# A change to a kernel

A Trainium2 kernel in raw Bass. Each change is traced through the code before it is run; then its result is given, and at the end why.

## The inputs

From the reference program:

~~~python
kernel_name = 'mk_gnn_resnorm_d2_gnn_r32_5546b2'
~~~

The reference program's inputs, by name, type and shape:

~~~text
x: float32 [3125, 128]
src: int32 [53125]
dst: int32 [53125]
edge_type_8: int32 [53125]
L0_gnn_W_w: float32 [8, 128, 128]
L0_gnn_W_al: float32 [8, 128, 128]
L0_gnn_W_ar: float32 [8, 128, 128]
L0_gnn_W_res: float32 [128, 128]
L0_gnn_b_res: float32 [128]
L1_gnn_W1: float32 [128, 128]
L1_gnn_b1: float32 [128]
L1_gnn_g1: float32 [128]
L1_gnn_be1: float32 [128]
L1_gnn_W2: float32 [128, 128]
L1_gnn_b2: float32 [128]
L1_gnn_g2: float32 [128]
L1_gnn_be2: float32 [128]
L1_gnn_W3: float32 [128, 128]
L1_gnn_b3: float32 [128]
~~~

## The kernel

This version passes the check below. Parts that the changes do not touch are left out, as marked.

~~~python
import concourse.bass as bass
from concourse import mybir
from contextlib import ExitStack, contextmanager
import numpy as np
F32 = mybir.dt.float32
F16 = mybir.dt.float16
I32 = mybir.dt.int32
ALU = mybir.AluOpType
ACT = mybir.ActivationFunctionType
AX = mybir.AxisListType
P = 128
N = 3125
F = 128
E = 53125
T = 8
EPS = 1e-5
NB = (N + P - 1) // P
LAST = N - (NB - 1) * P
NPAD = NB * P
KT = (E + P - 1) // P
KG = KT + NB + 1
EB = 4
ER = KT // EB
EW = EB * P
ETAIL = E - (ER - 1) * EW
CH = 448
NCH = 7
DW = NCH * CH
NOWHERE = 4095
RING = 4
ROUNDS = (NB - 1) // RING
TB = E // N
MARGIN = 5
GW = 16
GB = P // GW
NG = DW // GW
GH = NG // 2
GR = 32
GROWS = 12
GE = GR * GROWS
GT = GE // P
KW = NB * GW
CROWS = (KT * P + GE) // GR
NTHR = 9
GCODE = 1 << 16
KCODE = 1 << 7
PAD_EDGE = (NOWHERE // GW) * GCODE
TR = 3
TROUNDS = (NB - 1) // TR
BATCH = [(0, 5), (5, 9), (9, 13), (13, 17)]
OHS = 6
AHS = 4
# ... lines 53 to 74 left out
def window_masks():
    gb = (np.arange(ER) * EW * N) // (E * GW) - 3
    g = np.arange(NG + 1)
    m = np.zeros((ER, NTHR + 1, NG + 1), np.float16)
    for k in range(NTHR):
        m[:, k] = g[None] == (gb + k)[:, None]
    m[:, NTHR] = g[None] >= (gb + NTHR)[:, None]
    return m.reshape(ER, -1)
class Chain:
    def __init__(self, eng, sem):
        self.eng, self.sem, self.n, self.at = eng, sem, 0, 0
    def step(self, ins):
        self.n += 1
        ins.then_inc(self.sem, 1)
        self.eng.wait_ge(self.sem, self.at + self.n)
    @contextmanager
    def rounds(self, first, last, per):
        n0 = self.n
        with self.eng.Fori(first, last) as i:
            self.at = (i - first) * per if first else i * per
            yield i
        assert self.n - n0 == per, (self.n - n0, per)
        self.n = n0 + (last - first) * per
        self.at = 0
def build(nc, x, src, dst, etype, W_w, W_res, b_res, W1, b1, g1, be1, W2, b2, g2, be2, W3, b3, const, masks, out):
    ctx = ExitStack()
    with ctx:
        def sb(name, shape, dt):
            return ctx.enter_context(nc.sbuf_tensor(name, shape, dt))
        def sem(name):
            return ctx.enter_context(nc.semaphore(name))
        table = nc.dram_tensor("node_table", (NPAD, T * 2 * F), F16, kind="Internal").ap()
        table_rows = table.rearrange("n (t f) -> (n t) f", f=2 * F)
        res_dram = nc.dram_tensor("residual_rows", (NPAD, F), F32, kind="Internal").ap()
        y_dram = nc.dram_tensor("y_rows", (NPAD, F), F32, kind="Internal").ap()
        dis_dram = nc.dram_tensor("degree_roots", (NB, P), F32, kind="Internal").ap()
        x1_dram = nc.dram_tensor("x1_rows", (NPAD, F), F32, kind="Internal").ap()
        packed = nc.dram_tensor("packed_edges", (CROWS, GR), I32, kind="Internal").ap()
# ... lines 113 to 129 left out
        vall = sb("vall", [P, 8], F32)
        flag = sb("flag", [P, 1], I32)
        valid = sb("valid", [P, 1], F32)
        bst = sb("bst", [P, 8, 6], F32)
# ... lines 134 to 138 left out
        U = sb("U", [P, 8 * F], F32)
        def u(a, n=1):
            return U[:, a * F:(a + n) * F]
        w1t, w2t, w3t, w4t, xs1, hbr, ob1, hb1 = (u(a) for a in range(8))
        R = sb("R", [P, 6400], F32)
        S = R[:, 0:NPAD]
# ... lines 145 to 151 left out
        A = sb("A", [P, NB, DW], F16)
        Aflat = A[:, :, :].rearrange("p s d -> p (s d)")
        taken = [0]
        def early(n, dt=F32, parts=P):
            a = taken[0]
            taken[0] += n
            assert taken[0] * 2 <= NB * DW
            return Aflat[0:parts, 2 * a:2 * (a + n)].bitcast(dt)
# ... lines 160 to 198 left out
        acc = ctx.enter_context(nc.psum_tensor("acc", [P, NCH, 512], F32))
        pst = ctx.enter_context(nc.psum_tensor("pst", [P, 4, P], F32))
# ... lines 201 to 219 left out
        s_vsum = sem("s_vsum")
        s_flag = sem("s_flag")
        s_bnd = sem("s_bnd")
        s_bnp = sem("s_bnp")
# ... lines 224 to 231 left out
        s_vq = sem("s_vq")
        s_pass = sem("s_pass")
        block = ctx.enter_context(nc.Block())
        def blk(c):
            return bass.ds(c * P, P)
        def over_blocks(eng, body):
            with eng.Fori(0, ROUNDS) as i:
                for b in range(RING):
                    body(i * RING + b, i, b)
            body(NB - 1, ROUNDS, 0)
        def rounds_of(b):
            return ROUNDS + (b == 0)
        def table_stored(b):
            return 16 * (TROUNDS + (b == 0)) + 16
        def chunk(c):
            return bass.ds(c * CH, CH)
        def unsorted(eng):
            eng.wait_ge(s_flag, 1)
            return eng.value_load(flag[0:1, 0:1], min_val=0, max_val=1)
        g_et = sem("g_et")
        g_col = sem("g_col")
        g_rl = sem("g_rl")
        g_rt = sem("g_rt")
        g_rh = sem("g_rh")
        g_rm = sem("g_rm")
        g_ro = sem("g_ro")
# ... lines 258 to 267 left out
        g_blk = sem("g_blk")
        g_blk2 = sem("g_blk2")
        g_used = sem("g_used")
        g_res = [sem(f"g_res{b}") for b in range(RING)]
# ... lines 272 to 288 left out
        def agg_pool(pool, q):
            name, k = stages[q]
            rows = table_rows if name == "l0" else y_dram
            with pool.Fori(0, k // 2) as i:
                for b in range(2):
                    pool.wait_ge(g_isl, base_g[q] + i * 2 + b + 1)
                    pool.wait_ge(g_mm, base_mm[q] + i * 2 + b + 1)
                    pool.sem_inc(s_pass, 1)
                    pool.indirect_dma_start(out=(gath16 if name == "l0" else gath)[:, b, :], out_offset=None, in_=rows[:, :],
                                            in_offset=bass.IndirectOffsetOnAxis(ap=islot[:, b:b + 1], axis=0)
                                            ).then_inc(g_ga[b], 16)
        def agg_dve(dve, q):
            name, k = stages[q]
            def tiles(i):
                for b in range(2):
                    if name != "deg":
                        if base_g[q] or not isinstance(i, int):
                            dve.wait_ge(g_ga[b], 16 * (base_g[q] // 2) + i * 16)
                        col = row_col if name == "l0" else src_col
                        nc.vector.tensor_copy(islot[:, b:b + 1], col[:, bass.ds(i * 2 + b, 1)]).then_inc(g_isl, 1)
                    dve.wait_ge(g_mm, base_mm[q] + i * 2 + b + 1)
                    nc.vector.tensor_scalar((onehot16 if name == "l0" else onehot)[:, b, :], iota, dst_col[:, bass.ds(i * 2 + b, 1)], None,
                                            ALU.is_equal).then_inc(g_oh, 1)
# ... lines 312 to 337 left out
        def agg_done(eng, q):
            eng.wait_ge(g_mm, base_mm[q] + 2 + stages[q][1])
# ... lines 340 to 342 left out
            def residual(first, l0):
                def body(c, i, b):
                    sp.wait_ge(g_used, first + c + 1)
                    rows = LAST if isinstance(c, int) else P
                    if l0:
                        sp.dma_start(xs[0:rows, b, :], x[bass.ds(c * P, rows), :]).then_inc(g_res[b], 16)
                        sp.dma_start(rs[:, b, :], res_dram[blk(c), :]).then_inc(g_res[b], 16)
                    else:
                        sp.dma_start(xs[:, b, :], x1_dram[blk(c), :]).then_inc(g_res[b], 16)
                return body
            def result(stage, dram):
                def body(c, i, b):
                    sp.wait_ge(g_blk, NB * stage + c + 1)
                    rows = LAST if dram is out and isinstance(c, int) else P
                    sp.dma_start(dram[bass.ds(c * P, rows), :], ob[0:rows, b, :]).then_inc(g_st[b], 16)
                return body
            sp.sem_inc(g_rs, 16)
            def residual_rows(c):
                rows = LAST if isinstance(c, int) else P
                sp.wait_ge(g_rt, c + 1)
                sp.dma_start(xs[0:rows, 0, :], x[bass.ds(c * P, rows), :]).then_inc(g_rl, 16)
                sp.wait_ge(g_ro, c + 2)
                sp.dma_start(res_dram[blk(c), :], rs[:, 0, :]).then_inc(g_rs, 16)
# ... lines 366 to 378 left out
                def both(c, i, b):
                    load(c, i, b)
                    put(c, i, b)
# ... lines 382 to 409 left out
            def copy_block(stage, func, bias=None, scale=None):
                def body(c, i, b):
                    act.wait_ge(g_tr, NB * stage + c + 1)
                    act.sem_inc(s_pass, 1)
                    kw = {} if bias is None else dict(bias=bias, scale=scale)
                    nc.scalar.activation(hb[:, b, :], gS[:, blk(c)], func, **kw).then_inc(g_hb, 1)
                return body
            def dis_block(c, i, b):
                act.wait_ge(g_tr, c + 1)
                act.sem_inc(s_pass, 1)
                nc.scalar.copy(hb[:, b, :], gB[:, blk(c)]).then_inc(g_hb, 1)
# ... lines 421 to 428 left out
            def l0_block(c, i, b):
                first(c, i, b)
                act.wait_ge(g_exp, c * 2 + 1)
                nc.scalar.activation(w2t, w1t, ACT.Exp).then_inc(g_exp, 1)
                act.wait_ge(g_var, c * 2 + 1)
                nc.scalar.activation(sd[:, 0:1], mv[:, 0, 1:2], ACT.Sqrt, bias=eps[:], scale=1.0).then_inc(g_var, 1)
                act.wait_ge(g_tr2, c + 1)
                act.sem_inc(s_pass, 1)
                nc.scalar.copy(gS[:, blk(c)], pst[:, 2 + b % 2, :]).then_inc(g_back, 1)
# ... lines 438 to 443 left out
                    body = copy_block(2 + j, ACT.Copy)
                elif j < 3:
                    act.wait_ge(g_bn, j)
                    body = copy_block(2 + j, ACT.Relu, gs[:, 1:2], gs[:, 0:1])
                else:
                    body = copy_block(2 + j, ACT.Relu, cols[:, 6:7], 1.0)
                act.wait_ge(g_tr, RING + NB * (2 + j))
                over_blocks(act, body)
                if j < 2:
                    for c in range(NCH):
                        act.wait_ge(g_drain, NCH * (2 + j) + c + 1)
                        nc.scalar.activation(gS[:, chunk(c)], gS[:, chunk(c)], ACT.Identity,
                                             bias=cols[:, 3 * j:3 * j + 1], scale=1.0).then_inc(g_bias, 1)
                    act.wait_ge(g_var, nvar + 1)
                    nc.scalar.activation(sd[:, 0:1], mv[:, 0, 1:2], ACT.Sqrt, bias=eps[:], scale=1.0).then_inc(g_var, 1)
                    nvar += 2
                else:
                    act.wait_ge(g_drain, NCH * (3 + j))
            first = copy_block(6, ACT.Identity, cols[:, 6:7], 1.0)
            def fin_block(c, i, b):
                first(c, i, b)
                act.wait_ge(g_var, nvar + c * 2 + 1)
                nc.scalar.activation(sd[:, 0:1], mv[:, 0, 1:2], ACT.Sqrt, bias=eps[:], scale=1.0).then_inc(g_var, 1)
            act.wait_ge(g_tr, RING + NB * 6)
            over_blocks(act, fin_block)
        def general_dve(dve):
            vq = Chain(dve, g_vq)
            dve.sem_inc(g_used, RING)
            dve.sem_inc(g_blk2, 1)
            dve.wait_ge(g_et, 1)
            for j, col in enumerate((src_col, dst_col)):
                v = nc.vector.tensor_copy(col[:, 0:KT].rearrange("q (p b) -> q b p", b=EB),
                                          acc[:, j, 0:KT].rearrange("q (b p) -> q b p", b=EB))
            v.then_inc(g_col, 1)
            dve.wait_ge(g_const, 1)
            agg_dve(dve, 0)
            dve.wait_ge(g_drain, NCH)
            nc.vector.reciprocal(gB, gB).then_inc(g_dis, 1)
            def dis_block(c, i, b):
                dve.wait_ge(g_tr, RING + c + 1)
                nc.vector.tensor_copy(disC[:, bass.ds(c, 1)], pst[:, b % 2, 0:1]).then_inc(g_blk2, 1)
            over_blocks(dve, dis_block)
            agg_dve(dve, 1)
            def norm(c, nv):
                vq.step(nc.vector.bn_stats(bst[:, 0, :], w3t))
                dve.sem_inc(s_pass, 1)
                nc.vector.bn_aggr(mv[:, 0, :], bst[:, 0, :]).then_inc(g_var, 1)
                dve.wait_ge(g_var, nv + c * 2 + 2)
                vq.step(nc.vector.reciprocal(sd[:, 1:2], sd[:, 0:1]))
            def write_out(c, b, stored, nblk):
                dve.wait_ge(g_st[b], stored)
                nc.vector.tensor_scalar(ob[:, b, :], w3t, mv[:, 0, 0:1], sd[:, 1:2], ALU.subtract,
                                        ALU.mult).then_inc(g_blk, 1)
                dve.wait_ge(g_blk, nblk + c + 1)
            def l0_block(c, i, b):
                dve.wait_ge(g_tr, RING + NB + c + 1)
                dve.wait_ge(g_res[b], 32 * i + 32)
                vq.step(nc.vector.tensor_tensor(w4t, pst[:, b % 2, :], rs[:, b, :], ALU.add))
                nc.vector.tensor_scalar(w1t, w4t, 0.0, None, ALU.min).then_inc(g_exp, 1)
                vq.step(nc.vector.scalar_tensor_tensor(w3t, w4t, 0.0, xs[:, b, :], ALU.max, ALU.add))
                dve.sem_inc(g_used, 1)
                dve.wait_ge(g_exp, c * 2 + 2)
                vq.step(nc.vector.scalar_tensor_tensor(w3t, w2t, -1.0, w3t, ALU.add, ALU.add))
                norm(c, 0)
                write_out(c, b, 16 * i + 16, 0)
            with vq.rounds(0, ROUNDS, RING * 5) as i:
                for b in range(RING):
                    l0_block(i * RING + b, i, b)
            l0_block(NB - 1, ROUNDS, 0)
            nvar = 2 * NB
            for j in range(4):
                def y_block(c, i, b):
                    dve.wait_ge(g_tr, RING + NB * (2 + j) + c + 1)
                    dve.wait_ge(g_st[b], 16 * ((j + 1) * rounds_of(b) + i) + 16)
                    nc.vector.tensor_scalar(ob[:, b, :], pst[:, b % 2, :], disC[:, bass.ds(c, 1)], None,
                                            ALU.mult).then_inc(g_blk, 1)
                over_blocks(dve, y_block)
                agg_dve(dve, 2 + j)
                agg_done(dve, 2 + j)
                for c in range(NCH):
                    nc.vector.tensor_tensor(gS[:, chunk(c)], acc[:, c, 0:CH], gB[:, chunk(c)],
                                            ALU.mult).then_inc(g_drain, 1)
                if j < 2:
                    for c in range(NCH):
                        dve.wait_ge(g_bias, NCH * j + c + 1)
                        w = min(N, (c + 1) * CH) - c * CH
                        v = nc.vector.bn_stats(bst[:, c, :], gS[:, c * CH:c * CH + w])
                    vq.step(v)
                    nc.vector.bn_aggr(mv[:, 0, :], bst[:, 0:NCH, :].rearrange("p c s -> p (c s)")).then_inc(g_var, 1)
                    dve.wait_ge(g_var, nvar + 2)
                    nvar += 2
                    batch_norm(vq, j).then_inc(g_bn, 1)
            def fin_block(c, i, b):
                dve.wait_ge(g_tr, RING + NB * 6 + c + 1)
                dve.wait_ge(g_res[b], 32 * rounds_of(b) + 16 * i + 16)
                vq.step(nc.vector.tensor_tensor(w3t, pst[:, b % 2, :], xs[:, b, :], ALU.add))
                dve.sem_inc(g_used, 1)
                norm(c, nvar)
                write_out(c, b, 16 * (5 * rounds_of(b) + i) + 16, NB * 5)
            with vq.rounds(0, ROUNDS, RING * 3) as i:
                for b in range(RING):
                    fin_block(i * RING + b, i, b)
            fin_block(NB - 1, ROUNDS, 0)
        def general_pe(pe):
            pe.wait_ge(s_w1, 16 * 12)
            pe.sem_inc(g_rt, 1)
            with pe.Fori(0, NB) as c:
                pe.wait_ge(g_rl, 16 * c + 16)
                pe.wait_ge(g_ro, c + 1)
                nc.tensor.transpose(pst[:, 0, :], xs[:, 0, :], ident[:]).then_inc(g_rt, 1)
                pe.wait_ge(g_rh, c + 1)
                nc.tensor.matmul(pst[:, 1, :], hb[:, 0, :], Wres[:], start=True, stop=False)
                nc.tensor.matmul(pst[:, 1, :], ones[0:1, :], bres[:], start=False, stop=True).then_inc(g_rm, 1)
            pe.wait_ge(g_ro, NB + 1)
            for j in range(2):
                for b in range(EB):
                    m = nc.tensor.transpose(acc[:, j, b * ER:(b + 1) * ER], e_f[0:ER, j, b * P:(b + 1) * P],
                                            ident[0:ER, 0:ER])
            m.then_inc(g_et, 1)
            pe.wait_ge(g_col, 1)
            pe.wait_ge(g_const, 1)
            agg_pe(pe, 0)
            pe.sem_inc(g_tr, RING)
            def dis_block(c, i, b):
                pe.wait_ge(g_hb, c + 1)
                pe.wait_ge(g_blk2, c + 1)
                nc.tensor.transpose(pst[:, b % 2, :], hb[:, b, :], ident[:]).then_inc(g_tr, 1)
            over_blocks(pe, dis_block)
            pe.wait_ge(g_blk2, NB + 1)
            agg_pe(pe, 1)
            def l0_block(c, i, b):
                pe.wait_ge(g_hb, NB + c + 1)
                nc.tensor.transpose(pst[:, b % 2, :], hb[:, b, :], ident[:]).then_inc(g_tr, 1)
                pe.wait_ge(g_blk, c + 1)
                nc.tensor.transpose(pst[:, 2 + b % 2, :], ob[:, b, :], ident[:]).then_inc(g_tr2, 1)
            over_blocks(pe, l0_block)
            pe.wait_ge(g_back, NB)
            for j in range(4):
                def y_block(c, i, b):
                    pe.wait_ge(g_hb, NB * (2 + j) + c + 1)
                    pe.wait_ge(g_blk, NB * (j + 1) + c)
                    nc.tensor.matmul(pst[:, b % 2, :], hb[:, b, :], Wc[:, min(j, 2), :], start=True,
                                     stop=True).then_inc(g_tr, 1)
                over_blocks(pe, y_block)
                agg_pe(pe, 2 + j)
            def fin_block(c, i, b):
                pe.wait_ge(g_hb, NB * 6 + c + 1)
                pe.wait_ge(g_blk, NB * 5 + c)
                nc.tensor.transpose(pst[:, b % 2, :], hb[:, b, :], ident[:]).then_inc(g_tr, 1)
            over_blocks(pe, fin_block)
        def batch_norm(vq, j):
            vq.step(nc.vector.reciprocal(sd[:, 1:2], sd[:, 0:1]))
            vq.step(nc.vector.tensor_tensor(gs[:, 0:1], sd[:, 1:2], cols[:, 3 * j + 1:3 * j + 2], ALU.mult))
            vq.step(nc.vector.tensor_tensor(sd[:, 1:2], mv[:, 0, 0:1], gs[:, 0:1], ALU.mult))
            return nc.vector.tensor_tensor(gs[:, 1:2], cols[:, 3 * j + 2:3 * j + 3], sd[:, 1:2], ALU.subtract)
        def power_scale(vq, rows, at, n, times=None):
            b = small[:, 12:12 + n]
            vq.step(nc.vector.reduce_max(b, rows, axis=AX.X))
            if times is not None:
                vq.step(nc.vector.tensor_scalar(b, b, times, None, ALU.mult))
            vq.step(nc.vector.tensor_scalar(b, b, 1e-30, None, ALU.max))
            vq.step(nc.vector.tensor_scalar(b.bitcast(I32), b.bitcast(I32), 0x7F800000, None, ALU.bitwise_and))
            vq.step(nc.vector.tensor_scalar(scl[:, 8 + at:8 + at + n], b, 2.0 ** -14, None, ALU.mult))
            vq.step(nc.vector.reciprocal(scl[:, at:at + n], scl[:, 8 + at:8 + at + n]))
        k_start = sem("k_start")
        k_ix = sem("k_ix")
        k_ld = [sem(f"k_ld{q}") for q in range(4)]
        k_oh = sem("k_oh")
        k_pt = sem("k_pt")
        k_ao = sem("k_ao")
        k_pa = sem("k_pa")
        k_pg = sem("k_pg")
        k_av = sem("k_av")
        k_acc = sem("k_acc")
        k_ldm = sem("k_ldm")
        k_rt = sem("k_rt")
        k_rh = sem("k_rh")
        k_rm = sem("k_rm")
        k_ro = sem("k_ro")
        k_z = sem("k_z")
        k_ex = sem("k_ex")
        k_var = sem("k_var")
        k_sq = sem("k_sq")
        k_ob = sem("k_ob")
        k_x1s = sem("k_x1s")
        k_tx = sem("k_tx")
        k_hbx = sem("k_hbx")
        k_y = sem("k_y")
        k_yh = sem("k_yh")
        k_yl = sem("k_yl")
        k_dt = sem("k_dt")
        k_dr = sem("k_dr")
        k_ds = sem("k_ds")
        k_db = sem("k_db")
        k_js = sem("k_js")
        k_jd = sem("k_jd")
        k_jh = sem("k_jh")
        k_jf = sem("k_jf")
        k_dcc = sem("k_dcc")
        k_ch = sem("k_ch")
        k_se = sem("k_se")
        k_bv = sem("k_bv")
        k_bs = sem("k_bs")
        k_bn = sem("k_bn")
        k_mx = sem("k_mx")
        k_x1l = sem("k_x1l")
        k_fa = sem("k_fa")
        k_ft = sem("k_ft")
        k_fv = sem("k_fv")
        k_fs = sem("k_fs")
        k_fm = sem("k_fm")
# ... lines 655 to 658 left out
        HALF = MARGIN
        L0B = 7 - 1
        NGR = (NB + 3) // 4
        NJ = 1 + (NB - 1) // 4
        first_in = U[:, 512:512 + F]
        def group_in(k):
            return U[:, k * F:(k + 1) * F]
# ... lines 666 to 674 left out
        def batches(last):
            return BATCH[:2] if last else BATCH
        def tiles_of(last, q):
            a, e = batches(last)[q]
            return a, min(e, KT - TB * (NB - 1)) if last else e
        def over_rounds(eng, body):
            body(0, True, False)
            with eng.Fori(1, NB - 1) as j:
                body(j, False, False)
            body(NB - 1, False, True)
        def bank_of(j):
            return j % 2
        def bank(b):
            return b if isinstance(b, int) else bass.ds(b, 1)
        def quick_pool(pool):
            pool.wait_ge(s_idx, 1)
            def gathers(j, first, last):
                for q in range(len(batches(last))):
                    pool.wait_ge(k_ix, 4 * j + q + 1)
                    if not first:
                        pool.wait_ge(k_pt, TB * (j - 1) + BATCH[q][1])
                    pool.sem_inc(s_pass, 1)
                    a, e = tiles_of(last, q)
                    for i in range(a, e):
                        pool.indirect_dma_start(out=ghl[:, i, 0:2 * F], out_offset=None, in_=table_rows[:, :],
                                                in_offset=bass.IndirectOffsetOnAxis(ap=islot_q[:, i:i + 1], axis=0)
                                                ).then_inc(k_ld[q], 16)
# ... lines 702 to 706 left out
            def load(m):
                if not isinstance(m, int) or m:
                    sp.wait_ge(k_z, m)
                rows = LAST if isinstance(m, int) and m == NB - 1 else P
                sp.dma_start(xs1[0:rows], x[bass.ds(m * P, rows), :]).then_inc(k_ldm, 16)
            def store(m):
                sp.wait_ge(k_ob, m + 1)
                sp.dma_start(x1_dram[blk(m), :], ob1).then_inc(k_x1s, 16)
# ... lines 715 to 738 left out
        def quick_act(act):
# ... lines 740 to 745 left out
            def finish_exp(m):
                act.wait_ge(k_z, m + 1)
                nc.scalar.activation(w2t, w1t, ACT.Exp).then_inc(k_ex, 1)
            def finish_roots(m):
                act.wait_ge(k_var, m + 1)
                nc.scalar.activation(sd[:, 0:1], mv[:, 0, 1:2], ACT.Sqrt, bias=eps[:], scale=1.0)
                nc.scalar.activation(sd[:, 1:2], small[:, 20:21], ACT.Sqrt).then_inc(k_sq, 1)
            def finish_turn(m):
                act.wait_ge(k_tx, m + 1)
                nc.scalar.copy(hb1, acc[:, 4, 0:F]).then_inc(k_hbx, 1)
            def residual(m):
                act.wait_ge(k_rt, m + 1)
                nc.scalar.copy(hbr, pst[:, 0, :]).then_inc(k_rh, 1)
            def residual_out(m):
                act.wait_ge(k_rm, m + 1)
                nc.scalar.copy(rs1[:], pst[:, 1, :]).then_inc(k_ro, 1)
            def finish_y(m):
                act.wait_ge(k_y, m + 1)
                act.sem_inc(s_pass, 1)
                nc.scalar.activation(Yhl[:, bass.ds(m, 1), 0:F], acc[:, 5:6, 0:F], ACT.Copy,
                                     scale=dcc[:, bass.ds(m, 1)]).then_inc(k_yh, 1)
            def work(j, first, last):
                n = len(batches(last))
                for q in range(n):
# ... lines 770 to 782 left out
                    if not first and not last and q == 1:
                        finish_exp(j - 1)
                    if not first and q == min(2, n - 1):
                        finish_roots(j - 1)
                    if q == 2:
# ... lines 788 to 806 left out
                def apply(g, cols_in, operand):
                    bias, scale = (gs[:, 1:2], gs[:, 0:1]) if q < 3 else (cols[:, 6:7], 1.0)
                    nc.scalar.activation(operand, S[:, cols_in], ACT.Relu, bias=bias, scale=scale).then_inc(k_js, 1)
                def high(g, blocks):
                    act.wait_ge(k_jd, NJ * (q - 1) + g + 1)
                    act.sem_inc(s_pass, 1)
                    for k, n in enumerate(blocks):
                        v = nc.scalar.activation(Yhl[:, bass.ds(n, 1), 0:F], pst[:, k:k + 1, :], ACT.Copy,
                                                 scale=dcc[:, bass.ds(n, 1)])
                    v.then_inc(k_jh, 1)
                def four(g):
                    return [4 * g - 3 + k for k in range(4)]
# ... lines 819 to 833 left out
            def roots(g):
                w = min(4, NB - 4 * g)
                act.wait_ge(k_fv, g + 1)
                nc.scalar.activation(sdf[:, g % 4, 0:w], mvf[:, g % 4, 0:w, 1], ACT.Sqrt, bias=eps[:],
                                     scale=1.0).then_inc(k_fs, 1)
            def outputs(g):
                w = min(4, NB - 4 * g)
                act.wait_ge(k_fm, g + 1)
                if g >= 2:
                    act.wait_ge(k_out[g % 2], 16 * (g // 2))
                for k in range(w):
                    v = nc.scalar.activation(of[:, g % 2, k * F:(k + 1) * F], wf[:, g % 4, k * F:(k + 1) * F],
                                             ACT.Identity, bias=nshift[:, g % 4, k:k + 1], scale=sdf[:, g % 4, k:k + 1])
                v.then_inc(k_fo, 1)
            def with_bias(g):
                w = min(512, NPAD - 512 * g)
                act.wait_ge(k_se, NCH * 3 + min(NCH, (512 * g + w + CH - 1) // CH))
                if g >= 2:
                    act.wait_ge(k_ft, g - 1)
                nc.scalar.activation(U[:, (g % 2) * 512:(g % 2) * 512 + w], S[:, 512 * g:512 * g + w], ACT.Identity,
                                     bias=cols[:, 6:7], scale=1.0).then_inc(k_fa, 1)
# ... lines 855 to 865 left out
        def quick_dve(dve, vq):
# ... lines 867 to 870 left out
            def finish_z(m, bk):
                dve.wait_ge(k_acc, m + 1)
                dve.wait_ge(k_ro, m + 1)
                stt(w4t, acc[:, bank(bk), 0:F], scl[:, 8:9], rs1[:], ALU.mult, ALU.add)
                vq.step(nc.vector.tensor_scalar(small[:, 20:21], acc[:, bank(bk), F:F + 1], 1.0, None, ALU.add))
                stt(w3t, w4t, 0.0, xs1, ALU.max, ALU.add)
                nc.vector.tensor_scalar(w1t, w4t, 0.0, None, ALU.min).then_inc(k_z, 1)
            def finish_stats(m):
                dve.wait_ge(k_ex, m + 1)
                vq.step(stt(w3t, w2t, -1.0, w3t, ALU.add, ALU.add))
                vq.step(nc.vector.bn_stats(bst[:, 0, :], w3t))
                dve.sem_inc(s_pass, 1)
                nc.vector.bn_aggr(mv[:, 0, :], bst[:, 0, :]).then_inc(k_var, 1)
            def finish_x1(m):
                dve.wait_ge(k_sq, m + 1)
                vq.step(nc.vector.reciprocal(sd[:, 2:4], sd[:, 0:2]))
                if isinstance(m, int) and m == NB - 1:
                    vq.step(nc.vector.tensor_tensor(sd[:, 3:4], sd[:, 3:4], valid[:], ALU.mult))
                nc.vector.tensor_scalar(disC[:, bass.ds(m, 1)], sd[:, 3:4], 1.0, None, ALU.mult)
                nc.vector.tensor_scalar(dcc[:, bass.ds(m, 1)], sd[:, 3:4], scl[:, 1:2], None, ALU.mult)
                dve.wait_ge(k_x1s, 16 * m + 16)
                nc.vector.tensor_scalar(ob1, w3t, mv[:, 0, 0:1], sd[:, 2:3], ALU.subtract, ALU.mult).then_inc(k_ob, 1)
            def finish_low(m):
                dve.wait_ge(k_yh, m + 1)
                stt(Yhl[:, bass.ds(m, 1), F:2 * F].rearrange("p a f -> p (a f)"), acc[:, 5, 0:F],
                    dcc[:, bass.ds(m, 1)], Yhl[:, bass.ds(m, 1), 0:F].rearrange("p a f -> p (a f)"), ALU.mult,
                    ALU.subtract).then_inc(k_yl, 1)
            def work(j, first, last):
                n = len(batches(last))
                for q in range(n):
# ... lines 901 to 920 left out
                    for i in range(a, e):
                        if i >= OHS:
                            dve.wait_ge(k_pt, TB * j + i - OHS + 1)
                        elif not first:
                            before = max(t for t in range(TB) if t % OHS == i)
                            dve.wait_ge(k_pt, TB * (j - 1) + before + 1)
                        w = P if HALF <= i < TB - HALF else 2 * P
# ... lines 928 to 941 left out
            for q in range(4):
                if q:
                    if q == 3:
                        vq.step(nc.vector.reduce_max(small[:, 16:17], mx[:, 0:NCH], axis=AX.X))
                        vq.step(nc.vector.tensor_scalar(small[:, 16:17], small[:, 16:17], cols[:, 6:7], 0.0, ALU.add,
                                                        ALU.max))
                        vq.step(magnitude(wabs[:], Wc[:, 2, :]))
                        nc.vector.tensor_scalar(wabs[:], wabs[:], small[:, 16:17], 1.01, ALU.mult,
# ... lines 950 to 953 left out
                    def low(g, blocks):
                        dve.wait_ge(k_jh, NJ * (q - 1) + g + 1)
                        for k, n in enumerate(blocks):
                            v = stt(Yhl[:, bass.ds(n, 1), F:2 * F].rearrange("p a f -> p (a f)"), pst[:, k, :],
                                    dcc[:, bass.ds(n, 1)], Yhl[:, bass.ds(n, 1), 0:F].rearrange("p a f -> p (a f)"),
                                    ALU.mult, ALU.subtract)
                        v.then_inc(k_jf, 1)
# ... lines 961 to 963 left out
                def stats(c):
                    w = min(N, (c + 1) * CH) - c * CH
                    dve.wait_ge(k_se, NCH * q + c + 1)
                    if q < 2:
                        return nc.vector.bn_stats(bst[:, c, :], S[:, c * CH:c * CH + w])
                    return nc.vector.reduce_max(mx[:, c:c + 1], S[:, c * CH:c * CH + w], axis=AX.X)
                def evacuate(c):
                    dve.wait_ge(k_ch, NCH * q + c + 1)
                    stt(S[:, chunk(c)], acc[:, c, 0:CH], scl[:, 9 + q:10 + q], disB[:, chunk(c)], ALU.mult,
                        ALU.mult).then_inc(k_se, 1)
# ... lines 974 to 991 left out
            def scales(g):
                w = min(4, NB - 4 * g)
                dve.wait_ge(k_fs, g + 1)
                vq.step(nc.vector.reciprocal(sdf[:, g % 4, 0:w], sdf[:, g % 4, 0:w]))
                stt(nshift[:, g % 4, 0:w], mvf[:, g % 4, 0:w, 0], -1.0, sdf[:, g % 4, 0:w], ALU.mult,
                    ALU.mult).then_inc(k_fm, 1)
            def rows(g):
                w = min(4, NB - 4 * g)
                dve.wait_ge(k_ft, g + 1)
                if g >= 4:
                    dve.wait_ge(k_fo, g - 3)
                ps = pst if g % 2 else acc[:, 0, :].rearrange("p (c f) -> p c f", f=F)
                for c0, c1, x1v, off in ((4 * g, min(4 * g + w, S1), x1a, 0), (max(4 * g, S1), 4 * g + w, x1b, S1)):
                    if c0 < c1:
                        lo, hi = c0 - 4 * g, c1 - 4 * g
# ... lines 1007 to 1026 left out
        def quick_pe(pe):
            pe.wait_ge(k_start, 1)
            pe.wait_ge(s_w1, 16 * 12)
            def residual_turn(m):
                pe.wait_ge(k_ldm, 16 * m + 16)
                nc.tensor.transpose(pst[:, 0, :], xs1, ident[:]).then_inc(k_rt, 1)
            def residual_product(m):
                pe.wait_ge(k_rh, m + 1)
                nc.tensor.matmul(pst[:, 1, :], hbr, Wres[:], start=True, stop=False)
                nc.tensor.matmul(pst[:, 1, :], ones[0:1, :], bres[:], start=False, stop=True).then_inc(k_rm, 1)
            def finish_turn(m):
                pe.wait_ge(k_ob, m + 1)
                nc.tensor.transpose(acc[:, 4, 0:F], ob1, ident[:]).then_inc(k_tx, 1)
            def finish_y(m):
                pe.wait_ge(k_hbx, m + 1)
                pe.wait_ge(k_yl, m + 1)
                nc.tensor.matmul(acc[:, 5, 0:F], hb1, Wc[:, 0, :], start=True, stop=True).then_inc(k_y, 1)
# ... lines 1044 to 1092 left out
            def begin_last_chunk(blocks):
                for s in blocks:
                    for half in range(2):
                        nc.tensor.matmul(acc[:, NCH - 1, 0:CH], Yhl[:, s, half * F:(half + 1) * F],
                                         A[:, s, (NCH - 1) * CH:DW], start=(s == 0 and half == 0), stop=False)
# ... lines 1098 to 1105 left out
            for q in range(4):
# ... lines 1107 to 1112 left out
                def job(g, operands):
                    pe.wait_ge(k_js, NJ * (q - 1) + g + 1)
                    for k, operand in enumerate(operands):
                        v = nc.tensor.matmul(pst[:, k, :], operand, Wc[:, min(q, 2), :], start=True, stop=True)
                    v.then_inc(k_jd, 1)
                four = [group_in(k) for k in range(4)]
                def add(s):
                    for half in range(2):
                        for c in range(NCH - (q == 0)):
                            if isinstance(s, int):
                                lhs, rhs = Yhl[:, s, half * F:(half + 1) * F], A[:, s, c * CH:(c + 1) * CH]
                            else:
                                lhs = Yhl[:, bass.ds(s, 1), half * F:(half + 1) * F].rearrange("p a f -> p (a f)")
                                rhs = A[:, bass.ds(s, 1), c * CH:(c + 1) * CH].rearrange("p a f -> p (a f)")
                            nc.tensor.matmul(acc[:, c, 0:CH], lhs, rhs, start=(isinstance(s, int) and half == 0),
                                             stop=False)
# ... lines 1129 to 1139 left out
                def finish_chunk(c, blocks, last=True):
                    out_, cols_ = (acc[:, c:c + 1, 0:CH], slice(c * CH, (c + 1) * CH)) if isinstance(c, int) else \
                        (acc[:, bass.ds(c, 1), 0:CH], bass.ds(c * CH, CH))
                    for s in blocks:
                        for half in range(2):
                            v = nc.tensor.matmul(out_, Yhl[:, s, half * F:(half + 1) * F], A[:, s, cols_],
                                                 start=False, stop=(s == NB - 1 and half == 1))
                    if last:
                        v.then_inc(k_ch, 1)
# ... lines 1149 to 1153 left out
            def turn_rows(g):
                w = min(4, NB - 4 * g)
                pe.wait_ge(k_fa, g + 1)
                if g >= 2:
                    pe.wait_ge(k_fv, g - 1)
                ps = pst if g % 2 else acc[:, 0, :].rearrange("p (c f) -> p c f", f=F)
                for k in range(w):
                    v = nc.tensor.transpose(ps[:, k, :], U[:, (g % 2) * 512 + k * F:(g % 2) * 512 + (k + 1) * F],
                                            ident[:])
                v.then_inc(k_ft, 1)
# ... lines 1164 to 1174 left out
        def load_x(eng, c, b):
            rows = LAST if isinstance(c, int) and c == NB - 1 else P
            eng.dma_start(xs[0:rows, b, :], x[bass.ds(c * P, rows), :]).then_inc(s_xin[b], 16)
# ... lines 1178 to 1194 left out
            def store(c, i, b):
                sp.wait_ge(s_tlo, c + 1)
                sp.dma_start(table[blk(c), :], trow[:, b, :, :].rearrange("p t f -> p (t f)")).then_inc(s_tw[b], 16)
            def stores(first, last):
                with sp.Fori(first, last) as i:
                    for b in range(TR):
                        store(i * TR + b, i, b)
# ... lines 1202 to 1271 left out
            def turned(c, b):
                act.wait_ge(s_xt, c + 1)
                nc.scalar.copy(hb[:, b, :], pst[:, b, :]).then_inc(s_xTs, 1)
            def high(c, i, b):
                act.wait_ge(s_mm1, c + 1)
                act.wait_ge(s_tw[b], 16 * i + 16)
                nc.scalar.activation(trow[:, b, :, 0:F],
                                     acc[:, 2 * b:2 * b + 2, :].rearrange("p a (u f) -> p (a u) f", f=F), ACT.Copy,
                                     scale=scl[:, 0:1]).then_inc(s_thi, 1)
            def turn_and_load(c, b):
                turned(c, b)
                load_x(act, c + TR, b)
# ... lines 1284 to 1315 left out
        def stt(*a, **k):
            return nc.vector.scalar_tensor_tensor(*a, **k)
        def magnitude(o, i):
            return nc.vector.tensor_scalar(o.bitcast(I32), i.bitcast(I32), 0x7FFFFFFF, None, ALU.bitwise_and)
        @block.vector
        def _(dve):
# ... lines 1322 to 1327 left out
            def per_tile(v):
                return v.unsqueeze(2).to_broadcast([ER, EB, P])
            def as_tiles(v):
                return v.rearrange("p (b e) -> p b e", b=EB)
            half = NB // 2
            dve.wait_ge(s_xa[0], 16)
            nc.vector.tensor_reduce(small[:, 3:4], x_all[:, 0:half, :].rearrange("p c f -> p (c f)"), AX.X, ALU.max,
                                    apply_absolute_value=True)
            dve.wait_ge(s_xa[1], 32)
            vq.step(nc.vector.tensor_reduce(small[:, 4:5], x_all[:, half:NB, :].rearrange("p c f -> p (c f)"), AX.X,
                                            ALU.max, apply_absolute_value=True))
            nc.vector.tensor_tensor(bounds[:, 0:1], small[:, 3:4], small[:, 4:5], ALU.max)
            dve.wait_ge(s_w, 16)
            nc.vector.tensor_reduce(bounds[:, 1:1 + F], Ww.rearrange("k (t f) -> k f t", t=T), AX.X, ALU.max,
                                    apply_absolute_value=True).then_inc(s_bnd, 1)
            dve.wait_ge(s_const, 4)
            dve.wait_ge(s_e, 16 * 8)
            nc.vector.tensor_copy(ef[:, 0, :], n)
            vq.step(nc.vector.tensor_copy(ef[:, 1, :], d))
            dve.wait_ge(s_bnp, 1)
            vq.step(nc.vector.tensor_copy(small[:, 5:6], acc[:, 5, 0:1]))
            power_scale(vq, acc[:, 5:6, 1:1 + F], 0, 1, small[:, 5:6])
            dve.sem_inc(s_scl, 1)
            def threshold(m):
                return nc.vector.tensor_scalar(tmp, ef[:, 1, :], cst[0:ER, 8 + m:9 + m], None, ALU.is_lt, ALU.add,
                                               accum_out=cnt[0:ER, m:m + 1])
            def low(c, b):
                dve.wait_ge(s_thi, c + 1)
                stt(trow[:, b, :, F:2 * F], acc[:, 2 * b:2 * b + 2, :].rearrange("p a (u f) -> p (a u) f", f=F),
                    scl[:, 0:1], trow[:, b, :, 0:F], ALU.mult, ALU.subtract).then_inc(s_tlo, 1)
            dve.wait_ge(s_cst, 16 * 2)
            low(0, 0)
            vq.step(threshold(0))
            vq.step(threshold(1))
            vq.step(threshold(2))
            low(1, 1)
            vq.step(threshold(3))
            vq.step(threshold(4))
            low(2, 2)
            vq.step(threshold(5))
            vq.step(threshold(6))
            low(3, 0)
            vq.step(threshold(7))
            vq.step(threshold(8))
            nc.vector.tensor_copy(cnt16[:, 0:NTHR], cnt[0:ER])
            nc.vector.tensor_copy(cnt16[:, NTHR:NTHR + 1], cst[0:ER, 0:1]).then_inc(s_cnt, 1)
            low(4, 1)
            nc.vector.tensor_scalar(t_src[0:ER], n, 7, None, ALU.logical_shift_right)
            vq.step(nc.vector.tensor_scalar(t_dst[0:ER], d, 4, None, ALU.logical_shift_right))
            low(5, 2)
            vq.step(stt(e_pack[0:ER], t_src[0:ER], float(GW * KCODE - P), n, ALU.mult, ALU.add))
            vq.step(stt(e_pack[0:ER], d, float(KCODE), e_pack[0:ER], ALU.mult, ALU.add))
            low(6, 0)
            stt(e_pack[0:ER], t_dst[0:ER], float(GCODE - GW * KCODE), e_pack[0:ER], ALU.mult,
                ALU.add).then_inc(s_pack, 1)
            low(7, 1)
            dve.wait_ge(s_off, 1)
            vq.step(nc.vector.tensor_copy(off_i[0:GH, 0:4], acc[0:GH, 5, 0:4]))
            vq.step(nc.vector.tensor_scalar(off_i[0:GH, 0:2], off_i[0:GH, 0:2], 5, None, ALU.logical_shift_right))
            for h in range(2):
                v = nc.vector.tensor_tensor(g_idx[0:GH, h, :], g_m[0:GH, :],
                                            off_i[0:GH, h:h + 1].to_broadcast([GH, GROWS]), ALU.add)
            v.then_inc(s_gidx, 1)
            low(8, 2)
            nc.vector.tensor_tensor(as_tiles(ef[:, 3, :]), as_tiles(ef[:, 1, :]), per_tile(base), ALU.subtract)
            stt(ef[:, 2, :], n, float(T), e_int[0:ER, 2, :], ALU.mult, ALU.add).then_inc(s_ef, 1)
            stt(small[0:GH, 0:2], off_i[0:GH, 0:2], -float(GR), off_i[0:GH, 2:4], ALU.mult, ALU.add)
            with dve.Fori(3, TROUNDS - 3) as i:
                for b in range(TR):
                    low(i * TR + b, b)
            c = (TROUNDS - 3) * TR
            low(c, 0)
            nc.vector.tensor_copy(valid[:], cst[:, 3:4])
            vq.step(nc.vector.tensor_copy(d_next[0:ER], n_next[0:ER, 0:1]))
            vq.step(nc.vector.tensor_scalar(vall[0:GH, 6:8], small[0:GH, 0:2], float(GE), None, ALU.is_gt))
            vq.step(stt(tmp[:, 0:EW - 1], ef[:, 1, 0:EW - 1], 0.0, ef[:, 1, 1:EW], ALU.add, ALU.is_gt,
                        accum_out=vall[0:ER, 0:1]))
            low(c + 1, 1)
            nc.vector.tensor_tensor(vall[0:ER, 1:2], ef[:, 1, EW - 1:EW], d_next[0:ER], ALU.is_gt)
            nc.vector.tensor_copy(vall[0:ER, 2:3], cnt[0:ER, 0:1])
            nc.vector.tensor_tensor(vall[0:ER, 3:4], cst[0:ER, 0:1], cnt[0:ER, NTHR - 1:NTHR], ALU.subtract)
            vq.step(stt(as_tiles(tmp), as_tiles(ef[:, 1, :]), 0.0, per_tile(base), ALU.add, ALU.is_lt,
                        accum_out=vall[0:ER, 4:5]))
            low(c + 2, 2)
            vq.step(stt(as_tiles(tmp), as_tiles(ef[:, 1, :]), 0.0, per_tile(top), ALU.add, ALU.is_gt,
                        accum_out=vall[0:ER, 5:6]))
            nc.vector.reduce_sum(small[:, 2:3], vall[:], axis=AX.X).then_inc(s_viol, 1)
            c += TR
            low(c, 0)
            dve.wait_ge(s_w1, 16 * 12)
            magnitude(wtmp[:], Wc[:, :, :].rearrange("p j f -> p (j f)"))
            for j in range(2):
                magnitude(small[:, 6 + j:7 + j], cols[:, 3 * j + 1:3 * j + 2])
                v = magnitude(small[:, 8 + j:9 + j], cols[:, 3 * j + 2:3 * j + 3])
            vq.step(v)
            vq.step(stt(small[:, 10:12], small[:, 6:8], 1.01 * N ** 0.5, small[:, 8:10], ALU.mult, ALU.add))
            nc.vector.tensor_scalar(wtmp[:, 0:F], wtmp[:, 0:F], 1.01 * F ** 0.5, None, ALU.mult)
            for j in range(2):
                w = wtmp[:, (1 + j) * F:(2 + j) * F]
                v = nc.vector.tensor_scalar(w, w, small[:, 10 + j:11 + j], None, ALU.mult)
            v.then_inc(s_bnd, 1)
            low(c + 1, 1)
            e, t, w = g_e[0:GH], g_t[0:GH], g_w[0:GH]
            dve.wait_ge(s_gf, 16 * 2 * GROWS)
            nc.vector.tensor_scalar(t, e, P - 1, None, ALU.bitwise_and)
            for h in range(2):
                half_ = slice(h * GE, (h + 1) * GE)
                v = nc.vector.tensor_scalar(w[:, half_], e[:, half_], cst[0:GH, 1 + h:2 + h], None, ALU.subtract)
            vq.step(v)
            low(c + 2, 2)
            vq.step(nc.vector.tensor_scalar(w, w, 7, None, ALU.arith_shift_right))
            nc.vector.tensor_copy(g_a[0:GH], w)
            nc.vector.tensor_copy(g_b[0:GH], t).then_inc(s_gk, 1)
            for c in range(NB - 1 - TR, NB):
                low(c, c % TR)
            dve.wait_ge(s_vsum, 1)
            nc.vector.tensor_scalar(flag[:], acc[:, 6, 4:5], 1.0, None, ALU.min).then_inc(s_flag, 1)
            dve.wait_ge(s_bnp, 2)
            power_scale(vq, pst[:, 0:3, :], 1, 3)
            bad = unsorted(dve)
            with dve.If(bad == 0):
                quick_dve(dve, vq)
            with dve.Else():
                general_dve(dve)
        @block.tensor
        def _(pe):
            pe.wait_ge(s_const, 3)
            def turn(c, count, b):
                pe.wait_ge(s_xin[b], 16 * count + 16)
                if not isinstance(c, int) or c:
                    pe.wait_ge(s_xTs, c)
                nc.tensor.transpose(pst[:, b, :], xs[:, b, :], ident[:]).then_inc(s_xt, 1)
            def products(c, b):
                pe.wait_ge(s_xTs, c + 1)
                if not isinstance(c, int) or c >= 3:
                    pe.wait_ge(s_tlo, c - 2)
                for h in range(2):
                    v = nc.tensor.matmul(acc[:, 2 * b + h, 0:512], hb[:, b, :], Ww[:, h * 512:(h + 1) * 512],
                                         start=True, stop=True)
                v.then_inc(s_mm1, 1)
            def turn_next(i, b):
                turn(i * TR + b + 1, i + (b + 1) // TR, (b + 1) % TR)
            turn(0, 0, 0)
            turn_next(0, 0)
            pe.wait_ge(s_w, 16)
            products(0, 0)
            pe.wait_ge(s_const, 4)
            pe.wait_ge(s_bnd, 1)
            nc.tensor.matmul(acc[:, 5, 0:1 + F], ones[:], bounds[:], start=True, stop=True).then_inc(s_bnp, 1)
            turn_next(0, 1)
            products(1, 1)
            pe.wait_ge(s_scl, 1)
            turn_next(0, 2)
            products(2, 2)
            for b in range(TR):
                turn_next(1, b)
                products(TR + b, b)
            for b in range(2):
                turn_next(2, b)
                products(2 * TR + b, b)
            pe.wait_ge(s_tlo, 2 * TR)
            pe.wait_ge(s_cnt, 1)
            for j in range(4):
                h, nxt = j % 2, j // 2
                for m in range(NTHR + 1):
                    a = m * (NG + 1) + h * GH + nxt
                    v = nc.tensor.matmul(acc[0:GH, 5, j:j + 1], mask16[:, a:a + GH], cnt16[:, m:m + 1], start=(m == 0),
                                         stop=(m == NTHR))
            v.then_inc(s_off, 1)
            turn_next(2, 2)
            pe.wait_ge(s_gidx, 1)
            products(3 * TR - 1, 2)
            with pe.Fori(3, TROUNDS) as i:
                for b in range(TR):
                    turn_next(i, b)
                    products(i * TR + b, b)
            products(NB - 1, 0)
            pe.wait_ge(s_ef, 1)
            pe.wait_ge(s_tlo, NB - 2)
            for j in range(2):
                for b in range(EB):
                    v = nc.tensor.transpose(acc[:, 2 + j, b * ER:(b + 1) * ER], e_f[0:ER, 2 + j, b * P:(b + 1) * P],
                                            ident[0:ER, 0:ER])
            v.then_inc(s_et, 1)
            pe.wait_ge(s_viol, 1)
            nc.tensor.matmul(acc[:, 6, 4:5], ones[:], small[:, 2:3], start=True, stop=True).then_inc(s_vsum, 1)
            pe.wait_ge(s_bnd, 2)
            nc.tensor.matmul(pst[:, 0:3, :].rearrange("p q f -> p (q f)"), ones[:], wtmp[:], start=True,
                             stop=True).then_inc(s_bnp, 1)
            pe.wait_ge(s_gk, 1)
            pe.wait_ge(s_tlo, NB)
            for src_, bank in ((g_a, 4), (g_b, 0)):
                for h in range(2):
                    for e in range(GT):
                        v = nc.tensor.transpose(acc[:, bank + h, e * GH:(e + 1) * GH],
                                                src_[0:GH, h * GE + e * P:h * GE + (e + 1) * P], ident[0:GH, 0:GH])
            v.then_inc(s_gt, 1)
            pe.wait_ge(s_gc, 1)
            bad = unsorted(pe)
            with pe.If(bad == 0):
                quick_pe(pe)
            with pe.Else():
                general_pe(pe)
_INS = ["x", "src", "dst", "edge_type_8", "L0_gnn_W_w", "L0_gnn_W_res", "L0_gnn_b_res",
        "L1_gnn_W1", "L1_gnn_b1", "L1_gnn_g1", "L1_gnn_be1", "L1_gnn_W2", "L1_gnn_b2", "L1_gnn_g2", "L1_gnn_be2",
        "L1_gnn_W3", "L1_gnn_b3"]
def kernel(**inputs):
    import numpy as _np
    import concourse.bacc as _bacc
    from concourse import mybir as _mybir
    from concourse.bass_utils import run_bass_kernel_spmd as _run
    nc = _bacc.Bacc("TRN2", target_bir_lowering=False, num_devices=1)
    arrays, args = {}, []
    for name in _INS:
        a = _np.ascontiguousarray(inputs[name])
        arrays[f"in_{name}_dram"] = a
        args.append(nc.dram_tensor(f"in_{name}_dram", a.shape, _mybir.dt.from_np(a.dtype), kind="ExternalInput").ap())
    c = constants()
    arrays["const_dram"] = c
    args.append(nc.dram_tensor("const_dram", c.shape, _mybir.dt.float32, kind="ExternalInput").ap())
    m = window_masks()
    arrays["masks_dram"] = m
    args.append(nc.dram_tensor("masks_dram", m.shape, _mybir.dt.float16, kind="ExternalInput").ap())
    args.append(nc.dram_tensor("out_0_dram", (N, F), _mybir.dt.float32, kind="ExternalOutput").ap())
# ... lines 1552 to 1555 left out
~~~

## The check

Each version is built for the chip and then run in the instruction-level simulator with its race detector on. The run must end, and the outputs must be finite and agree with the reference within bounds. A version can fail by a data race, a semaphore race, a deadlock, NaN or inf, wrong values, a read of memory that it has not written, or a refusal by the build. The simulator fills memory that was never written with NaN and refuses most reads of bytes that still belong to an earlier tile.

## Change 1, to the kernel above

~~~diff
--- before.py
+++ after.py
@@ -1441,7 +1441,7 @@
             for c in range(NB - 1 - TR, NB):
                 low(c, c % TR)
             dve.wait_ge(s_vsum, 1)
-            nc.vector.tensor_scalar(flag[:], acc[:, 6, 4:5], 1.0, None, ALU.min).then_inc(s_flag, 1)
+            nc.vector.tensor_scalar(flag[:], acc[:, 6, 4:5], 1.0, None, ALU.max).then_inc(s_flag, 1)
             dve.wait_ge(s_bnp, 2)
             power_scale(vq, pst[:, 0:3, :], 1, 3)
             bad = unsorted(dve)
~~~

### Trace

1. The diff has one hunk, in the vector block after the loop `low(c, c % TR)`. `nc.vector.tensor_scalar(flag[:], acc[:, 6, 4:5], 1.0, None, ALU.min)` becomes the same instruction with `ALU.max`. It reads PSUM `acc` bank 6, column 4, writes SBUF `flag` ([P, 1], int32), and increments `s_flag` by 1. Shapes, operands, semaphore and count are unchanged.

2. Legality. `ALU.max` with immediate 1.0 and a PSUM float input is already used in this file: `stt(w3t, w4t, 0.0, xs1, ALU.max, ALU.add)` and `tensor_scalar(b, b, 1e-30, None, ALU.max)`. The output is int32 in SBUF, as before. The build has no new form to refuse.

3. The value read. `nc.tensor.matmul(acc[:, 6, 4:5], ones[:], small[:, 2:3], ...)` sums the per-partition violation counts, and `small[:, 2:3]` is `reduce_sum` over `vall`. Every entry of `vall` written in printed lines is a count or a comparison result, except column 3, `cst[0:ER, 0:1] - cnt[..., NTHR-1]`, a difference of counts. For sorted, well-distributed `dst` the sum is presumably 0; otherwise it is positive. With `min`, flag = min(sum, 1), so 0 or 1. With `max`, flag = max(sum, 1), so 1 when the sum is 0, and the sum itself when that is larger.

4. The flag's consumer. `eng.value_load(flag[0:1, 0:1], min_val=0, max_val=1)` yields `bad`, and `with dve.If(bad == 0)` chooses `quick_dve`, with `general_dve` in the Else. PE does the same. `unsorted` is the shared helper, so engines using it wait on `s_flag` and load the same word. With sum 0 the flag is 1, inside the declared bounds, and each engine takes the general side. With a sum of 5, say, the flag would be 5, outside `max_val=1`.

5. Which sum do the check's inputs give? `setup_inputs` is not printed beyond its name. The quick path is built for sorted `dst` with `TB = E // N` = 17 edges per node, `MARGIN = 5` and per-tile windows, so the inputs expected appear to have near-regular sorted `dst`. If they were unsorted, the passing code would run the general path with flag 1, and the sum would exceed 1 under max; the declared bound could then be violated. The file's heavy quick-path tuning points to sum 0, hence flag 1.

6. Does the general path compute the same result? It is a complete alternative: `agg_dve(dve, 0)` forms degrees, stage 1 gathers `l0` from `table_rows`, `l0_block` applies the residual, ELU and normalization, four further aggregations follow, and `fin_block` writes through `ob` to `out`. Nothing in it assumes unsorted edges: it uses onehot comparison over tiles and so accepts any order.

7. Is the general path safe from a race on entry? Its DVE code starts with `dve.sem_inc(g_used, RING)` and `wait_ge(g_et, 1)`. PE begins with `pe.wait_ge(s_w1, 16 * 12)`, then transposes `xs[:, 0, :]` into `pst[:, 0, :]` after `g_rl` and `g_ro`.

   The DVE reads `pst[:, 0:3, :]` in `power_scale(vq, pst[:, 0:3, :], 1, 3)` before branching. Could PE's transpose overwrite it? PE waits for `g_ro >= 1` first; whoever supplies that is in `general_act`, partly left out. The columns of `scl` that this call writes feed only the quick path afterwards, but a race would count.

   PE also waits on `s_gc` before branching; its producer is left out. `g_b` transposes into `acc` banks 0 and 1, and the general path's edge transposes reuse `acc[:, j, ...]` there; `s_gc` and `g_ro` NB+1 stand between.

8. Semaphore counts on the general side. `norm` increments `g_var` once on DVE, ACT adds one: c=0 waits for 2, c=24 waits for 50, matching `nvar = 2 * NB` = 50. `g_blk`: `write_out` brings 25, then four y stages 100 more, and `fin` waits from `NB * 5` = 125. `vq.rounds(0, ROUNDS, RING * 5)`: l0_block has steps w4t, w3t, w3t, bn_stats, reciprocal = 5, and fin has 3. These agree. `g_tr`: RING + 25 + 25 + 100 before fin = RING + NB*6, agreeing.

9. Left-out lines: `agg_dve`, `agg_pe`, `general_act`, `general_sp` and `general_pool` partly, so the entry ordering in step 7 is not settled by printed lines. The printed stages show matched waits and explicit `s_pass` increments, consistent with a path that was itself exercised.

10. Weighing. For sum 0 the edit costs speed only: a uniform, in-range flag selects the full fallback. The riskiest access is PE's write to `pst[:, 0, :]` after DVE's read in `power_scale`, held by `pe.wait_ge(g_ro, c + 1)`, whose first increment is unseen. A flag above 1 would need violating inputs. A pass is the forecast, with a race on the fallback or a bounds refusal as the remaining risks.

Verdict before the run: it passes the check (chance of passing: 77 in 100).

### Result

The version failed with a data race.

~~~text
PsumBankConflict: PSUM bank conflict (core 0): PE WRITE(pst) and the earlier DVE READ(pst) both use PSUM bank 7, partitions 0-31, and nothing orders them: the earlier instruction is DVE instruction #88 and engine PE is only synchronized with DVE instructions through #87.
Prior Instruction I-2663 : DVE TensorReduce wait:S[s_bnp]>=2 out=[dt.float32@small_set+12:[[24, 128], [1, 3]]] in=[dt.float32@pst_set:[[512, 128], [128, 3], [1, 128]]] op=AluOpType.max axis=AxisListType.X  update:S[s_vq]++1
Current Instruction I-7488 :  PE Matmult wait:S[g_ro]>=R[PE_tmp_7485] out=[dt.float32@pst_set:[[512, 128], [1, 128]]] in=[dt.float32@ident_set:[[128, 128], [1, 128]], dt.float32@A_set+16162:[[39200, 128], [1, 128]]] start_tensor_calc=True stop_tensor_calc=True is_transpose=True tile_size=(128, 128) tile_position=(0, 0)  update:S[g_rt]++1
~~~

## Trying a fix

The earlier access, I-2663 (DVE #88), is the `reduce_max` over `pst[:, 0:3, :]` in `power_scale`, issued after `s_bnp` >= 2. The later one, I-7488, is PE's transpose into `pst[:, 0, :]` in `general_pe`, waiting on `g_rl` and `g_ro`; both use bank 7. With `ALU.max` the flag is at least 1, so PE takes the Else side. The flag's `s_flag` increment precedes `power_scale`, so PE can be known synchronized only through #87, likely that flag write. Step 7 raised this pair but relied on `g_ro`, which does not supply the order. PE needs a signal sent after the DVE read. `general_dve` already sends one: `dve.sem_inc(g_blk2, 1)` follows the `vq.step` waits of `power_scale`. Waiting for it before the first transpose covers all later `pst` writes in program order and keeps `ALU.max`.

~~~diff
--- before.py
+++ after.py
@@ -547,4 +547,5 @@
         def general_pe(pe):
             pe.wait_ge(s_w1, 16 * 12)
+            pe.wait_ge(g_blk2, 1)
             pe.sem_inc(g_rt, 1)
             with pe.Fori(0, NB) as c:
~~~

The count of 1 on `g_blk2` is sent only after every `power_scale` step has completed, so the bank 7 read is ordered before PE's writes. DVE sends it before its first general-side wait, `g_et`, so no cycle forms. Its later `g_blk2` increments depend on PE's `g_tr`, issued after the new wait, so no count races. The main risk is another missing order or wrong value farther along the fallback, whose later left-out parts this run had not reached. Chance of passing: 77 in 100.

The patched version passed the check.

The run confirms that the missing order was the only fault the check met on this path; the patched version was not run on a chip. The patch cures it. Standing above `pe.sem_inc(g_rt, 1)`, the wait also holds back SP's first `x` load on the general side, which that increment releases; below that line it would guard the transpose equally. `ALU.max` still lets the flag exceed `max_val=1` for a larger sum.

## Why change 1 failed

The deciding rule is the check's: two engines that use one PSUM bank on the same partitions need an order between them. The Trainium skill's PSUM page says overlapping TensorE and VectorE accesses to one bank and quadrant raise an error. Before the change the flag likely sent the check's inputs to the quick side, so this pair was never reached. Whether the two overlap on a chip is unclear (not run): PE's write waits for the `x` load, which is issued after the flag.

The trace in hindsight. Step 7 asked the right question and left it at "PE waits for `g_ro >= 1` first". Step 10 called the access "held by" that wait, and its "costs speed only" is false for the same reason. Step 10 assumed an order that no printed line gives; step 7 had left open who supplies `g_ro`. Step 2 is also false, though it did not decide: neither line that it quotes for `ALU.max` reads PSUM or uses the immediate 1.0, since `w4t` and `b` lie in SBUF.

The printed code points the other way. `quick_pe` opens with `pe.wait_ge(k_start, 1)`, while `general_pe` opens with only the wait on `s_w1` and an increment. DVE's entry increments, on `g_used` and `g_blk2`, are not waited on by PE before its first transpose.

Step 9's "path that was itself exercised" does not follow: the same `general_pe` stood in the passing kernel, whose check likely never took it. Step 10's flag above 1 did not decide: the patched version keeps `ALU.max` and passes. The counts in step 8 hold.

To carry over. When a change sends a run down a branch that the check did not take before, take each engine's last access to a PSUM bank before the branch and find the wait that orders the other engine's first access to that bank inside it; a flag raised before that access does not cover it.
